# A change to a kernel

A Trainium2 kernel in raw Bass. Each change is traced through the code before it is run; then its result is given, and at the end why.

## The inputs

From the reference program:

~~~python
kernel_name = 'mk_adaln_d2_jaxref_r8_752c05'
~~~

The reference program's inputs, by name, type and shape:

~~~text
L0_attn_x: float32 [8, 512, 128]
L0_attn_in_proj_w: float32 [772, 128]
L0_attn_conv_w: float32 [512, 4]
L0_attn_conv_b: float32 [512]
L0_attn_dt_bias: float32 [4]
L0_attn_A_log: float32 [4]
L0_attn_D: float32 [4]
L0_attn_norm_w: float32 [256]
L0_attn_out_proj_w: float32 [128, 256]
L0_ffn_gate_w: float32 [8, 128]
L0_ffn_W1: float32 [8, 128, 128]
L0_ffn_b1: float32 [8, 128]
L0_ffn_W2: float32 [8, 128, 128]
L0_ffn_b2: float32 [8, 128]
L0_c: float32 [8, 128]
L0_wmod: float32 [128, 768]
L1_attn_Wq: float32 [128, 128]
L1_attn_bq: float32 [128]
L1_attn_Wk: float32 [128, 128]
L1_attn_bk: float32 [128]
L1_attn_Wv: float32 [128, 128]
L1_attn_bv: float32 [128]
L1_attn_Wo: float32 [128, 128]
L1_attn_bo: float32 [128]
L1_ffn_Wr: float32 [8, 128]
L1_ffn_br: float32 [8]
L1_ffn_W1: float32 [8, 512, 128]
L1_ffn_b1: float32 [8, 512]
L1_ffn_W2: float32 [8, 128, 512]
L1_ffn_b2: float32 [8, 128]
L1_ffn_gamma: float32 [128]
L1_ffn_beta: float32 [128]
L1_c: float32 [8, 128]
L1_wmod: float32 [128, 768]
~~~

## The kernel

This version passes the check below. Parts that the changes do not touch are left out, as marked.

~~~python
from contextlib import ExitStack
import concourse.bass as bass
from concourse import mybir
P = 128
F32 = mybir.dt.float32
F32R = mybir.dt.float32r
I32 = mybir.dt.int32
U32 = mybir.dt.uint32
ALU = mybir.AluOpType
ACT = mybir.ActivationFunctionType
AX = mybir.AxisListType
NB = 8
SEQ = 512
NC = SEQ // P
NT = NB * NC
D = 128
DI = 256
NH = 4
HD = DI // NH
NTAP = 4
NE = 8
FF = 512
NG = FF // P
EPS = 1e-5
CAP = int(1.25 * NB * SEQ / NE)
NTOK = NB * SEQ
REGION = NTOK + P
TILES = 2 * NTOK // P + NE
ROW = D + 4
class Chip:
    def __init__(self, nc, a, ctx):
        self.nc, self.a, self.ctx = nc, a, ctx
        self.bank = [ctx.enter_context(nc.psum_tensor(f"bank{i}", [P, 512], F32)) for i in range(8)]
        self.S = {}
        self.base = {}
        self.retired = []
        sb = lambda name, shape, dt=F32: ctx.enter_context(nc.sbuf_tensor(name, shape, dt))
# ... lines 38 to 52 left out
        self.queue = nc.dram_tensor("queue", (NE * REGION + NE * P, ROW), F32).ap()
        self.results = nc.dram_tensor("results", (2 * NTOK + 2 * NE * P, D), F32).ap()
# ... lines 55 to 60 left out
    def expert_weights(self, ctx):
        sb = lambda name, shape: ctx.enter_context(self.nc.sbuf_tensor(name, shape, F32))
        self.w1 = sb("w1", [P, NE, FF])
        self.w2 = sb("w2", [P, NE, NG, D])
        self.b1 = sb("b1", [P, NE, FF])
        self.b2 = sb("b2", [P, NE, D])
        self.gamma, self.beta = sb("gamma", [P, D]), sb("beta", [P, D])
        self.gg, self.gb = sb("gg", [P, NB, D]), sb("gb", [P, NB, D])
        self.starts, self.tile_rows, self.pad_at = sb("starts", [P, NE]), sb("tile_rows", [P, TILES]), sb("pad_at", [P, 1])
        self.pad_rows = sb("pad_rows", [P, 2 * NE, ROW])
    def sems(self, names, counting_on=()):
        for n in names:
            self.S[n] = self.ctx.enter_context(self.nc.semaphore(n))
        for n in counting_on:
            old, stands_at = self.retired.pop(0) if self.retired else (None, 0)
            self.S[n] = self.S[old] if old else self.ctx.enter_context(self.nc.semaphore(n))
            self.base[n] = stands_at
    def wait(self, e, name, n):
        if not isinstance(n, int) or n > 0:
            e.wait_ge(self.S[name], n + self.base[name] if name in self.base else n)
    def alone(self, e, s):
        if not isinstance(s, int):
            e.nop(nofuse=True)
def bc3(ap, n, m):
    return ap.rearrange("p (h o) -> p h o", o=1).broadcast_to([P, n, m])
def conditioning(nc, k, a, ctx, spare):
    x, ident, ones, mod, rows0, gate_rows = k.x, k.ident, k.ones, k.mod, k.rows0, k.gate_rows
    bank, S = k.bank, k.S
    k.sems(("c_in", "x_in", "aw_in", "c_tanh", "c_dve", "c_mm", "c_mod", "c_gate", "c_row_mm", "c_ev_a", "c_ev_d", "c_set"))
    sb = lambda name, shape, dt=F32: ctx.enter_context(nc.sbuf_tensor(name, shape, dt))
# ... lines 91 to 93 left out
    W = 2 * 6 * D
# ... lines 95 to 98 left out
    def start_sp(sp):
        for dst, key in ((cT[:], "cT"), (wmod, "wmod"), (pick, "pick"), (ident[:], "ident")):
            sp.dma_start(dst, a[key]).then_inc(S["c_in"], 16)
        sp.dma_start(x[:], a["x"].rearrange("b (c p) d -> p (b c) d", p=P)).then_inc(S["x_in"], 16)
        for dst, key in ((k.attn_w, "attn_w"), (k.attn_b, "attn_b"), (k.bv, "bv"), (k.bo, "bo"), (k.wr, "wr"), (k.br, "br"), (k.iota, "iota")):
            sp.dma_start(dst[:], a[key]).then_inc(S["aw_in"], 16)
    def start_pool(pool):
        nc.gpsimd.memset(k.half_neg[:], -0.5)
        nc.gpsimd.memset(k.eps[:], EPS)
        nc.gpsimd.memset(ones[:], 1.0).then_inc(S["c_set"], 1)
        pool.wait_ge(S["c_set"], 1)
    def start_act(act):
        ac = nc.scalar
# ... lines 112 to 114 left out
        for h in range(4):
            ac.activation(mrow[:, h // 2, 3 * (h % 2):3 * (h % 2) + 3, :].rearrange("b k d -> b (k d)"), bank[1 + h][0:NB, 0:3 * D],
                          ACT.Copy).then_inc(S["c_mod"], 1)
        for b in range(NB):
            act.wait_ge(S["c_row_mm"], 2 * b + 2)
            src = bank[2 + 2 * (b % 3)]
            ac.activation(gate_rows[:, 1, b, :], src[:, 0:D], ACT.Copy)
            ac.activation(k.moe_rows[:, b].rearrange("p k d -> p (k d)"), src[:, D:3 * D], ACT.Copy)
            ac.activation(gate_rows[:, 2, b, :], src[:, 3 * D:4 * D], ACT.Copy).then_inc(S["c_ev_a"], 1)
    def start_dve(dve):
        v = nc.vector
        n = [0]
        def step(ins):
            n[0] += 1
            ins.then_inc(S["c_dve"], 1)
            dve.wait_ge(S["c_dve"], n[0])
        dve.wait_ge(S["c_in"], 64)
        dve.wait_ge(S["c_tanh"], 1)
        step(v.tensor_scalar(cT[:], cT[:], 0.5, None, ALU.mult))
        step(v.scalar_tensor_tensor(out=cu[:], in0=cu[:], scalar=1.0, in1=cT[:], op0=ALU.add, op1=ALU.mult))
        dve.wait_ge(S["c_mod"], 4)
        gates = mrow[:, :, 2::3, :]
        step(v.tensor_scalar(sign, gates, 0.0, 2.0, ALU.is_ge, ALU.mult))
        step(v.tensor_scalar(size, gates, -1.0, None, ALU.mult))
        step(v.tensor_tensor(size, size, gates, ALU.max))
        step(v.tensor_scalar(size, size, 0.25, None, ALU.max))
        step(v.scalar_tensor_tensor(out=gates, in0=sign, scalar=1.0, in1=size, op0=ALU.subtract, op1=ALU.mult))
        step(v.tensor_scalar(mrow[:, :, 1::3, :], mrow[:, :, 1::3, :], 1.0, None, ALU.add))
        v.tensor_copy(mod[:].rearrange("p l k b -> p (l k b)"), bank[0][:, 0:12 * NB]).then_inc(S["c_gate"], 1)
        dve.wait_ge(S["c_gate"], 1)
        for l in range(2):
            for i in (1, 4):
                step(v.tensor_scalar(mod[:, l, i, :], mod[:, l, i, :], 1.0, None, ALU.add))
        for b in range(NB):
            dve.wait_ge(S["c_row_mm"], 2 * b + 1)
            src = bank[1 + 2 * (b % 3)]
            v.tensor_copy(rows0[:, b].rearrange("p k d -> p (k d)"), src[:, 0:3 * D])
            v.tensor_copy(gate_rows[:, 0, b, :], src[:, 3 * D:4 * D]).then_inc(S["c_ev_d"], 1)
    def start_pe(pe):
        t_ = nc.tensor
# ... lines 155 to 165 left out
        for b in range(NB):
# ... lines 167 to 170 left out
            t_.matmul(lo[:, 0:3 * D], pick[:, b, :], mrow[:, 0, 0:3, :].rearrange("b k d -> b (k d)"), start=True, stop=True)
            t_.matmul(lo[:, 3 * D:4 * D], pick[:, b, :], mrow[:, 0, 5, :], start=True, stop=True).then_inc(S["c_row_mm"], 1)
            t_.matmul(hi[:], pick[:, b, :], mrow[:, 1, 2:6, :].rearrange("b k d -> b (k d)"), start=True, stop=True).then_inc(S["c_row_mm"], 1)
    return start_sp, start_pool, start_act, start_dve, start_pe
def mixer(nc, chip, a):
    x, h_all, ident, mod, ones, lg, ix, rows0, bank, S = (
        chip.x, chip.h_all, chip.ident, chip.mod, chip.ones, chip.lg, chip.ix, chip.rows0, chip.bank, chip.S)
    half_neg, eps, wait, alone = chip.half_neg[:, 0:1], chip.eps[:, 0:1], chip.wait, chip.alone
    with ExitStack() as ctx:
        def sb(name, shape, dt=F32):
            return ctx.enter_context(nc.sbuf_tensor(name, shape, dt))
# ... lines 182 to 215 left out
        zs = sb("zs", [P, 2, NC, DI])
# ... lines 217 to 219 left out
        cum = sb("cum", [P, 2, NC * NH]); tot = sb("tot", [P, 2, NC * NH])
        xc = sb("xc", [P, 2, 4, P])
        xb = sb("xb", [P, 2, 3 * P])
        lt = sb("lt", [P, 2, 4 * P]); mt = sb("mt", [P, 2, 4 * P])
        xdt = sb("xdt", [P, 2, DI]); xdw = sb("xdw", [P, 2, DI]); xd = sb("xd", [P, 2, DI])
        state = sb("state", [P, DI]); state_d = sb("state_d", [P, DI])
        y1 = sb("y1", [P, DI]); y2 = sb("y2", [P, DI]); y3 = sb("y3", [P, DI])
        yz = sb("yz", [P, 2, DI]); ysq = sb("ysq", [P, DI]); ss = sb("ss", [P, 2, 1]); sse = sb("sse", [P, 2, 1]); rr = sb("rr", [P, 2, 1])
# ... lines 228 to 241 left out
        DVE_SETUP, POOL_SETUP = 3, 29
        FIRST, LAST = -9, NT + 3
        def slots(e, body):
            for s in range(FIRST, NC):
                body(s, s // NC, s % NC, lambda lag: 0 <= s - lag < NT)
            with e.Fori(1, NB - 3) as b:
                for c in range(NC):
                    body(b * NC + c, b, c, lambda lag: True)
            for s in range((NB - 3) * NC, LAST):
                body(s, s // NC, s % NC, lambda lag: 0 <= s - lag < NT)
        def slot_begins(e, s):
            for name in ("pe_slot", "act_slot", "dve_slot", "pool_slot"):
                wait(e, name, s - 2 - FIRST + 1)
        def hv(ap):
            return ap.rearrange("p (h o) -> p h o", h=NH)
        def bc3(ap, n, m):
            return ap.rearrange("p (h o) -> p h o", o=1).broadcast_to([P, n, m])
        @block.sync
        def _(sp):
            start_sp(sp)
            for dst, key in ((wstage[:, 0, :], "w_xbc"), (cwb, "conv_w"), (wz[:], "w_zdt"), (conv_b[:], "conv_b"), (dt_b[:], "dt_b"),
                             (a_log[:], "a_log"), (d_bc[:], "d_bc"), (norm_w[:], "norm_w"), (wo[:], "w_out"),
                             (gw[:], "gate_w"), (ident4[:], "ident4"), (sel[:], "sel"), (sel127[:], "sel127")):
                sp.dma_start(dst, a[key]).then_inc(S["w_in"], 16)
            sp.wait_ge(S["w_in"], 16 * 13)
            sp.wait_ge(S["aw_in"], 16 * 7)
        @block.gpsimd
        def _(pool):
# ... lines 270 to 272 left out
            def step(ins):
                n[0] += 1
                ins.then_inc(S["set_pool"], 1)
                pool.wait_ge(S["set_pool"], n[0])
# ... lines 277 to 294 left out
            def body(s, b, c, has):
# ... lines 296 to 302 left out
                if has(1):
                    cs = (c - 1) % 4
                    if cs in (1, 2):
                        wait(pool, "s_state", s - 1)
                        alone(pool, s)
                        q = b % 2
                        g.tensor_tensor(hv(state_d[:]), hv(state[:]),
                                        bc3(tot[:, q, cs * NH:cs * NH + NH], NH, HD), ALU.mult).then_inc(S["s_sd"], 1)
                    else:
                        pool.drain().then_inc(S["s_sd"], 1)
                if has(0):
                    p, q = c % 2, b % 2
                    wait(pool, "s_xb", s + 1)
                    wait(pool, "s_smm", s - 1)
                    wait(pool, "s_y3", s - 1)
                    g.tensor_tensor(xd[:, p, :], xb[:, p, 0:DI], d_bc[:], ALU.mult).then_inc(S["s_xd"], 1)
                    g.tensor_tensor(hv(xdt[:, p, :]), hv(xb[:, p, 0:DI]), bc3(dt[:, q, c * NH:c * NH + NH], NH, HD),
                                    ALU.mult).then_inc(S["s_xdt"], 1)
                    wait(pool, "s_xdt", s + 1)
                    wait(pool, "s_lt", s + 1)
                    g.tensor_tensor(hv(xdw[:, p, :]), hv(xdt[:, p, :]),
                                    lt[:, p, :].rearrange("p (h i) -> p h i", h=NH)[:, :, P - 1:P].broadcast_to([P, NH, HD]),
                                    ALU.mult).then_inc(S["s_xdw"], 1)
                if has(-9):
                    wait(pool, "ln1_xn", t + 1)
# ... lines 328 to 350 left out
                if has(3):
# ... lines 352 to 358 left out
                    g.tensor_copy(lg[:, t3, :], lgc[:, p, :])
                pool.drain().then_inc(S["pool_slot"], 1)
            slots(pool, body)
        @block.scalar
        def _(act):
# ... lines 364 to 368 left out
            def body(s, b, c, has):
# ... lines 370 to 382 left out
                    ac.activation(ct[:, q1, c, :], bank[1][:], ACT.Tanh, scale=0.5, bias=hconv_b[:, c:c + 1]).then_inc(S["f_t"], 1)
                tr = [has(-8), has(2), has(3)]
                if any(tr):
                    wait(act, "t_mm", s - FIRST + 1)
                if tr[0] and c == 0:
                    wait(act, "h_split", b + 2)
                if has(0):
                    wait(act, "s_tr", s + 1)
                    wait(act, "s_smm", s - 1)
                    ac.activation(xb[:, c % 2, :], bank[2][:, 0:3 * P], ACT.Copy).then_inc(S["s_xb"], 1)
                if tr[1]:
                    ac.activation(yt[:, c % 2, :], bank[7][:, P:P + DI], ACT.Copy).then_inc(S["t_y"], 1)
                if tr[0]:
                    ac.activation(h_new[:, c * P:c * P + P], bank[7][:, 0:P], ACT.Identity,
                                  scale=mod[:, 0, 1, bass.ds(b + 2, 1)], bias=mod[:, 0, 0, bass.ds(b + 2, 1)]).then_inc(S["h_staged"], 1)
                if tr[0] and c == 3:
                    wait(act, "h_staged", s + 9)
                    ac.activation(h_hi[:, 3:3 + SEQ], h_new[:], ACT.Copy).then_inc(S["h_split_hi"], 1)
                if tr[2]:
                    bb = b if c == 3 else b - 1
                    ac.activation(hc[:, (c + 1) % 2, :], bank[7][:, 3 * P:4 * P], ACT.Identity,
                                  scale=mod[:, 0, 4, bass.ds(bb, 1)], bias=mod[:, 0, 3, bass.ds(bb, 1)]).then_inc(S["t_h2"], 1)
                if has(-4) and c < 2:
                    k = 2 * c + 1
                    wait(act, "z_s", (b + 1) * 4 + k - 1)
                    wait(act, "z_mm", (b + 1) * 4 + k + 1)
                    ac.activation(zu[:, 1, :], bank[0][:, 0:DI], ACT.Copy, scale=0.5)
                    ac.activation(zt[:, 1, :], bank[0][:, 0:DI], ACT.Tanh, scale=0.5).then_inc(S["z_act"], 1)
                if has(-4) and c == 2:
# ... lines 412 to 419 left out
                if has(1):
                    wait(act, "s_yz", s)
                    wait(act, "s_ss", s - 1)
                    ac.activation(ysq[:], yz[:, (c + 1) % 2, :], ACT.Square, scale=1.0 / 16, accum_out=ss[:, (c + 1) % 2, :]).then_inc(S["s_ss"], 1)
                act.drain().then_inc(S["act_slot"], 1)
            slots(act, body)
        @block.vector
        def _(dve):
            start_dve(dve)
            dve.wait_ge(S["x_in"], 16)
            dve.wait_ge(S["c_ev_d"], NB)
            dve.wait_ge(S["c_row_mm"], 2 * NB)
            dve.wait_ge(S["c_row_mm"], 2 * NB)
            dve.wait_ge(S["c_row_mm"], 2 * NB)
            dve.wait_ge(S["c_row_mm"], 2 * NB)
            dve.wait_ge(S["c_row_mm"], 2 * NB)
            dve.wait_ge(S["c_dve"], 12)
            v = nc.vector
            n = [0]
            def step(ins):
                n[0] += 1
                ins.then_inc(S["set_dve"], 1)
                dve.wait_ge(S["set_dve"], n[0])
# ... lines 443 to 448 left out
            def count(n):
                return min(n, NT) if isinstance(n, int) else n
            def y_count(b, c):
                return 3 * b + c - 1 if c else 3 * b
            def body(s, b, c, has):
# ... lines 454 to 458 left out
                if has(-9):
                    v.bn_stats(st1[:, pn, :], x[:, s + 9, :]).then_inc(S["ln1_stats"], 1)
                wait(dve, "ln1_stats", count(s + 10))
                if has(0):
                    wait(dve, "f_t", b * 4 + 4)
                    wait(dve, "s_ymm", s - 1)
                    v.scalar_tensor_tensor(out=xc[:, p], in0=ct[:, b % 2, :, c * P:c * P + P], scalar=1.0,
                                           in1=cv[:, b % 2, :, c * P:c * P + P], op0=ALU.add, op1=ALU.mult).then_inc(S["s_xc"], 1)
                if has(-9):
                    v.bn_aggr(mv1[:, pn, :], st1[:, pn, :]).then_inc(S["ln1_mv"], 1)
                def z(i):
                    k = 2 * c + i
                    wait(dve, "z_act", (b + 1) * 4 + k + 1)
                    wait(dve, "s_yz", s - 1)
                    v.tensor_tensor(dtr[:, k * NH:k * NH + NH], bank[0][:, DI:DI + NH], dt_b[:], ALU.add).then_inc(S["z_dt"], 1)
                    v.scalar_tensor_tensor(out=zs[:, q1, k, :], in0=zt[:, i, :], scalar=1.0, in1=zu[:, i, :],
                                           op0=ALU.add, op1=ALU.mult).then_inc(S["z_s"], 1)
                if has(-4) and c < 2:
                    z(0)
                if has(-4) and c == 3:
                    wait(dve, "d_tr", b + 2)
                    alone(dve, s)
                    v.tensor_copy(da_t[:, q1, 1:P], bank[4][0:16, 257:384]).then_inc(S["d_tz"], 1)
                    v.tensor_tensor_scan(cum_t[:], bank[4][0:16, 256:384], zero16[:], 1.0, ALU.mult, ALU.add).then_inc(S["d_scan"], 1)
                if has(0):
                    wait(dve, "s_bc", s + 1)
                    v.tensor_tensor_scan(lt[:, p, :], bank[3][:], ident4[:], 0.0, ALU.mult, ALU.add).then_inc(S["s_lt"], 1)
                if has(-9):
                    wait(dve, "t_mm", s - 1 - FIRST + 1)
                    wait(dve, "ln1_rs", s + 10)
                    v.tensor_scalar(xn1[:, pn, :], x[:, s + 9, :], mv1[:, pn, 0:1], rs1[:, pn, :], ALU.subtract, ALU.mult).then_inc(S["ln1_xn"], 1)
                if has(0):
                    wait(dve, "s_lt", s + 1)
                    wait(dve, "s_g", s + 1)
                    wait(dve, "s_ymm", s - 1)
                    v.tensor_tensor(mt[:, p, :].rearrange("p (h i) -> p h i", h=NH), lt[:, p, :].rearrange("p (h i) -> p h i", h=NH),
                                    bank[6][:, DI:DI + P].rearrange("p (o i) -> p o i", o=1).broadcast_to([P, NH, P]),
                                    ALU.mult).then_inc(S["s_mt"], 1)
                if has(-8) and c == 3:
                    wait(dve, "h_split_hi", b + 3)
# ... lines 499 to 502 left out
                if has(-4) and c == 3:
                    wait(dve, "d_tr2", b + 2)
                    alone(dve, s)
                    v.tensor_copy(cum[:, q1, :], bank[4][:, 384:400]).then_inc(S["d_cum"], 1)
                if has(2):
                    wait(dve, "o_mm", s - 1)
                    wait(dve, "s_rr", s - 1)
                    v.scalar_tensor_tensor(out=x[:, s - 2, :], in0=bank[4][:, 0:P], scalar=rr[:, p, :], in1=x[:, s - 2, :],
                                           op0=ALU.mult, op1=ALU.add).then_inc(S["o_x"], 1)
                if has(1):
                    wait(dve, "s_smm", s)
                    wait(dve, "s_yz", s - 1)
                    wait(dve, "s_xd", s)
                    if cs:
                        alone(dve, s)
                        v.tensor_tensor(hv(y1[:]), hv(bank[5][:, DI:2 * DI]), bc3(cum[:, qs, cs * NH:cs * NH + NH], NH, HD), ALU.mult).then_inc(S["s_y1"], 1)
                    else:
                        v.tensor_tensor(y3[:], bank[5][:, 0:DI], xd[:, pn, :], ALU.add).then_inc(S["s_y3"], 1)
                wait(dve, "o_x", count(s - 1))
                if has(2):
                    alone(dve, s)
                    v.bn_stats(st2[:, p, :], x[:, s - 2, :]).then_inc(S["ln2_stats"], 1)
                if has(1):
                    wait(dve, "s_sd", s)
                    if cs in (1, 2):
                        v.tensor_tensor(state[:], state_d[:], bank[6][:, 0:DI], ALU.add).then_inc(S["s_state"], 1)
                    elif cs == 0:
                        wait(dve, "s_y3", s)
                        v.tensor_copy(state[:], bank[6][:, 0:DI]).then_inc(S["s_state"], 1)
                    if cs:
                        wait(dve, "s_y1", y_count(b, c))
                        v.tensor_tensor(y2[:], y1[:], bank[5][:, 0:DI], ALU.add).then_inc(S["s_y2"], 1)
                if has(-4) and c == 2:
                    wait(dve, "d_ln", b + 2)
                    v.scalar_tensor_tensor(out=dt[:, q1, :], in0=dtr[:], scalar=0.0, in1=dtl[:], op0=ALU.max, op1=ALU.add).then_inc(S["d_dt"], 1)
                wait(dve, "ln2_stats", count(s - 1))
                if has(2):
                    alone(dve, s)
                    v.bn_aggr(mv2[:, p, :], st2[:, p, :]).then_inc(S["ln2_mv"], 1)
                if has(1) and cs:
                    wait(dve, "s_y2", y_count(b, c))
                    v.tensor_tensor(y3[:], y2[:], xd[:, pn, :], ALU.add).then_inc(S["s_y3"], 1)
                if has(-4) and c == 3:
                    wait(dve, "d_mm", b + 2)
                    alone(dve, s)
                    v.tensor_copy(tot[:, q1, :], bank[4][:, 400:416]).then_inc(S["d_tot"], 1)
                if has(3):
                    wait(dve, "r_mm", s - 2)
                    v.tensor_copy(lgc[:, pn, :], bank[4][:, P:P + NE]).then_inc(S["r_lg"], 1)
                wait(dve, "r_lg", count(s - 2))
                if has(-4) and c == 2:
                    wait(dve, "d_dt", b + 2)
                    alone(dve, s)
                    v.tensor_tensor(dax[:], dt[:, q1, :], a_neg[:], ALU.mult).then_inc(S["d_dta"], 1)
                if has(1):
                    wait(dve, "s_y3", s)
                    wait(dve, "t_mm", s - 1 - FIRST + 1)
                    if isinstance(s, int):
                        v.tensor_tensor(yz[:, pn, :], y3[:], zs[:, qs, cs, :], ALU.mult).then_inc(S["s_yz"], 1)
                    else:
                        alone(dve, s)
                        v.tensor_tensor(yz[:, pn, :], y3[:], zs[:, qs, cs, :], ALU.mult).then_inc(S["s_yz"], 1)
                if has(3):
                    v.max(mx[:, pn, :], lgc[:, pn, :]).then_inc(S["r_mx"], 1)
                wait(dve, "r_mx", count(s - 2))
                wait(dve, "ln2_rs", count(s - 1))
                wait(dve, "t_mm", s - 1 - FIRST + 1)
                if has(2):
                    v.tensor_scalar(xn2[:, p, :], x[:, s - 2, :], mv2[:, p, 0:1], rs2[:, p, :], ALU.subtract, ALU.mult).then_inc(S["ln2_xn"], 1)
                if has(3):
                    v.max_index(mi[:, pn, :], mx[:, pn, :], lgc[:, pn, :]).then_inc(S["r_mi"], 1)
                if has(3):
                    wait(dve, "r_mi", s - 2)
                    v.tensor_copy(ix[:, s - 3, :], mi[:, pn, 0:2])
                if has(1) and cs == 3:
                    dve.drain().then_inc(S["s_state"], 1)
                dve.drain().then_inc(S["dve_slot"], 1)
            slots(dve, body)
        @block.tensor
        def _(pe):
            start_pe(pe)
            pe.wait_ge(S["c_ev_d"], NB)
# ... lines 585 to 588 left out
            def split3(dst, l_hi, l_lo, r_hi, r_lo, first, last):
                t_.matmul(dst, l_hi, r_hi, start=first, stop=False)
                t_.matmul(dst, l_lo, r_hi, start=False, stop=False)
                return t_.matmul(dst, l_hi, r_lo, start=False, stop=last)
            def body(s, b, c, has):
                slot_begins(pe, s)
                p, pn = c % 2, (c + 1) % 2
                q, q1 = b % 2, (b + 1) % 2
                def z(i):
                    k = 2 * c + i
                    wait(pe, "z_dt", (b + 1) * 4 + k)
                    split3(bank[0][:, 0:DI + NH], h_hi[:, 3 + k * P:3 + k * P + P], h_lo[:, 3 + k * P:3 + k * P + P],
                           wz_hi[:], wz_lo[:], True, True).then_inc(S["z_mm"], 1)
                if has(-4) and c == 0:
                    wait(pe, "h_split", b + 2)
                if has(-4) and c < 2:
                    z(0)
                if has(-4):
                    wait(pe, "f_t", s + 4)
                    for k in range(NTAP):
# ... lines 609 to 611 left out
                if has(-8) or has(2) or has(3):
                    for name, n in (("h_staged", s + 8), ("t_y", s - 2), ("t_h2", s - 3)):
                        wait(pe, name, min(n, NT) if isinstance(n, int) else n)
                    if has(2):
                        wait(pe, "s_yz", s - 1)
                        for k in range(2):
                            mm = t_.transpose(bank[7][:, P + k * P:2 * P + k * P], yz[:, p, k * P:k * P + P], ident[:])
# ... lines 619 to 621 left out
                    if has(-8):
                        wait(pe, "ln1_xn", s + 9)
                        mm = t_.transpose(bank[7][:, 0:P], xn1[:, p, :], ident[:])
                    mm.then_inc(S["t_mm"], 1)
                else:
                    pe.drain().then_inc(S["t_mm"], 1)
                if has(-4) and c == 3:
                    wait(pe, "d_da", b + 2)
# ... lines 630 to 632 left out
                if has(0):
                    wait(pe, "s_xc", s + 1)
                    wait(pe, "s_xb", s)
                    wait(pe, "s_lt", s)
                    wait(pe, "d_tz", b + 1)
                    for k in range(3):
                        mm = t_.transpose(bank[2][:, k * P:k * P + P], xc[:, p, k, :], ident[:])
                    mm.then_inc(S["s_tr"], 1)
                    for h in range(NH):
                        mm = t_.matmul(bank[3][:, h * P:h * P + P], sel[:, (c * NH + h) * P:(c * NH + h + 1) * P], da_t[:, q, :],
                                       start=True, stop=True)
                    mm.then_inc(S["s_bc"], 1)
                    wait(pe, "s_mt", s)
                    wait(pe, "s_state", s - 1)
                    t_.matmul(bank[6][:, DI:DI + P], xc[:, p, 2, :], xc[:, p, 3, :], start=True, stop=True).then_inc(S["s_g"], 1)
                if has(-4) and c < 2:
                    z(1)
                if has(-4) and c == 3:
                    wait(pe, "d_scan", b + 2)
                    alone(pe, s)
# ... lines 653 to 655 left out
                    wait(pe, "r_lg", s - 4 + 1)
                    if has(-4) and c == 3:
                        wait(pe, "d_cum", b + 2)
                    for k in range(2):
                        mm = t_.matmul(bank[4][:, 0:P], yt[:, p, k * P:k * P + P], wo8[:, b - 1 if c < 2 else b, k, :], start=(k == 0), stop=(k == 1))
                    mm.then_inc(S["o_mm"], 1)
                if has(1):
                    cs = (c - 1) % 4
                    wait(pe, "s_mt", s)
                    wait(pe, "s_xdt", s)
                    wait(pe, "s_y3", s - 1)
                    for h in range(NH):
                        mm = t_.matmul(bank[5][:, h * HD:h * HD + HD], mt[:, pn, h * P:h * P + P], xdt[:, pn, h * HD:h * HD + HD],
                                       start=True, stop=True)
                    if cs:
                        wait(pe, "s_state", s - 1)
                        mm = t_.matmul(bank[5][:, DI:2 * DI], xc[:, pn, 3, :], state[:], start=True, stop=True)
                    mm.then_inc(S["s_ymm"], 1)
                    if cs < 3:
                        wait(pe, "s_xdw", s)
                        if has(0):
                            wait(pe, "s_mt", s + 1)
                        t_.matmul(bank[6][:, 0:DI], xb[:, pn, DI:DI + P], xdw[:, pn, :], start=True, stop=True).then_inc(S["s_smm"], 1)
                    else:
                        pe.drain().then_inc(S["s_smm"], 1)
                if has(-4) and c == 3:
                    wait(pe, "d_cum", b + 2)
                    if has(2):
                        wait(pe, "o_x", s - 2 + 1)
                    t_.matmul(bank[4][:, 400:416], sel127[:], cum[:, q1, :], start=True, stop=True).then_inc(S["d_mm"], 1)
                if has(3):
                    wait(pe, "t_h2", s - 3 + 1)
                    wait(pe, "r_lg", s - 3)
                    wait(pe, "o_x", s - 2 + 1 if has(2) else s - 3 + 1)
                    if has(-4) and c == 3:
                        wait(pe, "d_tot", b + 2)
                    t_.matmul(bank[4][:, P:P + NE], hc[:, pn, :], gw[:], start=True, stop=True).then_inc(S["r_mm"], 1)
                pe.drain().then_inc(S["pe_slot"], 1)
            slots(pe, body)
    chip.retired = [(n, NT) for n in (
# ... lines 696 to 699 left out
def l0_experts(nc, k, a):
    x, h_all, ones, lg, ix, bank, S = k.x, k.h_all, k.ones, k.lg, k.ix, k.bank, k.S
    wait, alone = k.wait, k.alone
    k.sems(("g_step", "g_cnt", "g_flag", "g_in", "g_sh", "g_exp", "g_comb", "g_hmm", "g_hev", "g_ymm", "g_acc", "g_gated", "g_x"))
    with ExitStack() as ctx:
        sb = lambda name, shape, dt=F32: ctx.enter_context(nc.sbuf_tensor(name, shape, dt))
# ... lines 706 to 711 left out
        def any_expert_kept(e):
            e.wait_ge(S["g_flag"], 1)
            return e.value_load(flag[0:1, 0:1], min_val=0, max_val=1) != 0
        @block.vector
        def _(dve):
            v = nc.vector
            n = [0]
            def step(ins):
                n[0] += 1
                ins.then_inc(S["g_step"], 1)
                dve.wait_ge(S["g_step"], n[0])
# ... lines 723 to 731 left out
            with dve.If(any_expert_kept(dve)):
                step(v.tensor_reduce(peak[:], lg[:], AX.X, ALU.max))
                v.tensor_tensor(ex[:], lg[:], bc3(peak[:], NT, NE), ALU.subtract).then_inc(S["g_sh"], 1)
                dve.wait_ge(S["g_exp"], 1)
                step(v.tensor_reduce(total[:], ex[:], AX.X, ALU.add))
# ... lines 737 to 759 left out
        def _(sp):
            with sp.If(any_expert_kept(sp)):
                for dst, key in ((w1, "g_w1"), (w2, "g_w2"), (b1, "g_b1"), (b2, "g_b2")):
                    sp.dma_start(dst[:], a[key]).then_inc(S["g_in"], 16)
                sp.wait_ge(S["g_in"], 64)
# ... lines 765 to 768 left out
                def sequence(b):
                    wait(pool, "g_acc", (b + 1) * NE * NC)
                    wait(pool, "g_x", b)
                    alone(pool, b)
                    for c in range(NC):
                        ins = g.tensor_tensor(gated[:, c, :], acc[:, 0, c, :], k.gate_rows[:, 0, b, :], ALU.mult)
                    ins.then_inc(S["g_gated"], 1)
                    wait(pool, "g_gated", b + 1)
                    alone(pool, b)
                    g.tensor_tensor(x[:, bass.ds(b * NC, NC), :], x[:, bass.ds(b * NC, NC), :], gated[:], ALU.add).then_inc(S["g_x"], 1)
# ... lines 779 to 788 left out
                def sequence(b):
                    for e in range(NE):
                        wait(act, "g_hmm", b * NE + e + 1)
                        alone(act, b)
                        ac.activation(ht[:, e % 2, :], bank[e % 2][:], ACT.Relu, bias=b1[:, e:e + 1]).then_inc(S["g_hev"], 1)
# ... lines 794 to 803 left out
                def hidden(b, e):
                    wait(pe, "g_hev", b * NE + e)
                    t_.matmul(bank[e % 2][:], w1[:, e, :], h_all[:, b, :], start=True, stop=True).then_inc(S["g_hmm"], 1)
                def sequence(b):
                    hidden(b, 0)
                    for e in range(NE):
                        wait(pe, "g_hev", b * NE + e + 1)
                        wait(pe, "g_acc", (b * NE + e) * NC)
                        for c in range(NC):
                            y = bank[4 + e % 2][:, c * P:c * P + P]
                            t_.matmul(y, ht[:, e % 2, c * P:c * P + P], w2[:, e, :], start=True, stop=False)
                            mm = t_.matmul(y, ones[0:1, :], b2[:, e, :], start=False, stop=True)
                        mm.then_inc(S["g_ymm"], 1)
                        if e + 1 < NE:
                            hidden(b, e + 1)
# ... lines 819 to 821 left out
def attention(nc, k, a):
    x, h_all, ident, mod, lg, bank, S = k.x, k.h_all, k.ident, k.mod, k.lg, k.bank, k.S
    wait, alone = k.wait, k.alone
# ... lines 825 to 829 left out
    with ExitStack() as ctx:
        sb = lambda name, shape, dt=F32: ctx.enter_context(nc.sbuf_tensor(name, shape, dt))
# ... lines 832 to 850 left out
        def run(e, body):
            body(-1, True, False, False, False)
            body(0, True, True, False, False)
            body(1, True, True, True, False)
            body(2, True, True, True, True)
            with e.Fori(3, NB - 1) as s:
                body(s, True, True, True, True)
            body(NB - 1, False, True, True, True)
            body(NB, False, False, True, True)
            body(NB + 1, False, False, False, True)
        def rows(s):
            return bass.ds(s * NC, NC)
        @block.sync
        def _(sp):
            for dst, key in ((dest[:], "dest"), (tri[:], "tri"), (k.filled[:], "queue_starts")):
                sp.dma_start(dst, a[key]).then_inc(S["l_in"], 16)
            sp.wait_ge(S["l_in"], 48)
            for dst, key in ((k.gamma, "gamma"), (k.beta, "beta"), (k.pad_rows, "pad_rows"), (k.starts, "queue_starts"), (k.tile_rows, "tile_rows"), (k.pad_at, "pad_at"),
                             (k.w1, "w1"), (k.b1, "b1"), (k.w2, "w2"), (k.b2, "b2")):
                sp.dma_start(dst[:], a[key]).then_inc(S["l_in"], 16)
            sp.wait_ge(S["l_in"], 16 * 13)
            sp.dma_start(k.queue[NE * REGION:, :].rearrange("(e p) r -> p e r", p=P), k.pad_rows[:, NE:, :]).then_inc(S["l_in"], 16)
            sp.wait_ge(S["l_in"], 16 * 14)
# ... lines 874 to 923 left out
        def _(act):
            ac = nc.scalar
            act.wait_ge(S["a_set"], 1)
            def body(s, A, B, C, Q):
# ... lines 928 to 930 left out
                if C:
                    wait(act, "ot_mm", s)
                    ac.activation(oT[:], bank[0][:], ACT.Copy).then_inc(S["ot_ev"], 1)
                if B:
                    wait(act, "q_mm", s + 1)
# ... lines 936 to 938 left out
                if Q:
                    wait(act, "b_row", s - 1)
                    alone(act, s)
                    ac.activation(row[:, :, 1, 0:D], row[:, :, 0, 0:D], ACT.Copy)
                    ac.activation(h4_rows[:, rows(s - 2), :], row[:, :, 0, 0:D], ACT.Copy).then_inc(S["b_rows"], 1)
                for c in range(NC):
                    if B:
# ... lines 946 to 959 left out
        def _(dve):
# ... lines 961 to 964 left out
            def body(s, A, B, C, Q):
# ... lines 966 to 1010 left out
                if B:
                    for c in range(NC):
                        wait(dve, "p_t", NC * s + c + 1)
                        v.tensor_copy(pt[:, :, c * P:c * P + P], bank[7 if c % 2 == 0 else 3][:].rearrange("p (k q) -> p k q", k=NC)).then_inc(S["p_ev"], 1)
                    wait(dve, "op_x", NC * s)
                    alone(dve, s)
# ... lines 1017 to 1019 left out
                    def step(ins):
                        n[0] = n[0] + 1
                        ins.then_inc(S["q_step"], 1)
                        wait(dve, "q_step", n[0])
# ... lines 1024 to 1137 left out
def l1_experts(nc, k, a, out):
    x, ident, bank, S, filled, w1, w2, b1, b2 = k.x, k.ident, k.bank, k.S, k.filled, k.w1, k.w2, k.b1, k.b2
    wait, alone = k.wait, k.alone
    UN = 8
# ... lines 1142 to 1146 left out
    with ExitStack() as ctx:
        sb = lambda name, shape, dt=F32: ctx.enter_context(nc.sbuf_tensor(name, shape, dt))
# ... lines 1149 to 1158 left out
        def rounds(e, body):
            for s in range(-2, UN):
                body(s, s % UN, s // UN, lambda lag: 0 <= s - lag < TILES)
            with e.Fori(1, TILES // UN - 1) as i:
                for c in range(UN):
                    body(i * UN + c, c, i, lambda lag: True)
            for s in range(TILES - UN, TILES + 1):
                body(s, s % UN, s // UN, lambda lag: 0 <= s - lag < TILES)
        def expert(e, t):
            at = tile_e[0:1, t:t + 1] if isinstance(t, int) else tile_e[0:1, bass.ds(t, 1)]
            return e.value_load(at, min_val=0, max_val=NE - 1)
# ... lines 1170 to 1174 left out
            def load(t, c, rnd):
                wait(sp, f"y_out{c}", 16 * rnd)
                at = tile_at[0:1, t:t + 1] if isinstance(t, int) else tile_at[0:1, bass.ds(t, 1)]
                r = sp.value_load(at, min_val=0, max_val=(NE * REGION + NE * P) - P)
                sp.dma_start(xg[:, c, :], k.queue[bass.ds(r, P), :]).then_inc(S[f"tile_in{c}"], 16)
# ... lines 1180 to 1188 left out
            def bring(b, par, rnd):
                wait(sp, "s_2", NC * (b - 1))
                for i in range(2):
                    sp.dma_start(yy[:, par, i], rv[:, i, bass.ds(b * NC, NC), :]).then_inc(S[f"y_in{par}"], 16)
            def send(b):
                wait(sp, "f_x2", b + 1)
                sp.dma_start(ov[:, bass.ds(b * NC, NC), :], x[:, bass.ds(b * NC, NC), :]).then_inc(S["e_out"], 16)
# ... lines 1196 to 1227 left out
            def scale(i, par):
                b = 2 * i + par
                wait(pool, "f_mv", NC * (b + 1))
                wait(pool, "f_rs", b)
                wait(pool, "f_n", b - 1)
                g.tensor_tensor(ve[:], mv[:, par].rearrange("p c t -> p (c t)")[:, 1::2], k.eps[:], ALU.add).then_inc(S["f_ve"], 1)
                wait(pool, "f_ve", b + 1)
                g.tensor_tensor(rs[:, par, :], ve[:], k.half_neg[:], ALU.pow).then_inc(S["f_rs"], 1)
            def join(i, par):
                b = 2 * i + par
                wait(pool, "f_n", b + 1)
                wait(pool, "f_x2", b)
                alone(pool, i)
                g.tensor_tensor(ng[:], nn[:], gg[:, b, :].rearrange("p (o d) -> p o d", o=1).broadcast_to([P, NC, D]), ALU.mult).then_inc(S["f_g"], 1)
                wait(pool, "f_g", b + 1)
                alone(pool, i)
                g.tensor_tensor(x[:, bass.ds(b * NC, NC), :], x[:, bass.ds(b * NC, NC), :], ng[:], ALU.add).then_inc(S["f_x2"], 1)
# ... lines 1245 to 1256 left out
            def tile(s, c, i, has):
                p = c % 2
                if has(-2):
                    wait(act, "x_t", s + 3)
                    wait(act, "h_mm", s + 1)
                    ac.activation(xt[:, p, :], bank[p][:, 0:P], ACT.Copy).then_inc(S["x_ev"], 1)
                if has(0):
                    wait(act, "ht_mm", s + 1)
                    wait(act, "y_mm", s - 1)
                    ac.activation(ht[:, p, :], bank[4 + p][:], ACT.Relu).then_inc(S["ht_ev"], 1)
# ... lines 1267 to 1271 left out
            def step(ins):
                n[0] += 1
                ins.then_inc(S["e_step"], 1)
                dve.wait_ge(S["e_step"], n[0])
# ... lines 1276 to 1330 left out
            def norm(i, par):
                b = 2 * i + par
                wait(dve, "f_rs", b + 1)
                wait(dve, "f_g", b)
                for c in range(NC):
                    ins = v.tensor_scalar(nn[:, c, :], tgt[:, par, c, :], mv[:, par, c, 0:1], rs[:, par, c:c + 1], ALU.subtract, ALU.mult)
                ins.then_inc(S["f_n"], 1)
# ... lines 1338 to 1376 left out
def build_program(nc, a, out):
    with ExitStack() as ctx:
        k = Chip(nc, a, ctx)
        mixer(nc, k, a)
        l0_experts(nc, k, a)
        with ExitStack() as weights:
            k.expert_weights(weights)
            attention(nc, k, a)
            l1_experts(nc, k, a, out)
def _layouts(i):
# ... lines 1387 to 1402 left out
    return {
# ... lines 1404 to 1411 left out
        "a_log": rep(np.tile(i["L0_attn_A_log"], NC)),
# ... lines 1413 to 1416 left out
        "ident": eye, "ident4": f(np.tile(eye, (1, NC))), "sel": f(sel.reshape(16, 16 * P)), "sel127": sel127,
# ... lines 1418 to 1435 left out
def kernel(**inputs):
# ... lines 1437 to 1442 left out
    for name, v in _layouts({n: _np.asarray(v) for n, v in inputs.items()}).items():
        arrays["in_" + name] = v
        args[name] = nc.dram_tensor("in_" + name, v.shape, _mybir.dt.from_np(v.dtype), kind="ExternalInput").ap()
    out = nc.dram_tensor("out_x", (NB, SEQ, D), F32, kind="ExternalOutput").ap()
# ... lines 1447 to 1450 left out
~~~

## The check

Each version is built for the chip and then run in the instruction-level simulator with its race detector on. The run must end, and the outputs must be finite and agree with the reference within bounds. A version can fail by a data race, a semaphore race, a deadlock, NaN or inf, wrong values, a read of memory that it has not written, or a refusal by the build. The simulator fills memory that was never written with NaN and refuses most reads of bytes that still belong to an earlier tile. The race detector takes semaphore waits and drains, with what follows from them, as order. Queue order serves between TensorE's matmuls and transposes, except in the row-tile case below; on another engine it does not order a compute instruction's write after an earlier compute instruction's read, whatever the distance. It also counts as data races, when nothing orders them, two engines on one PSUM bank and 32-partition quadrant, reads included; two matmuls from different row tiles of one tiling mode into one bank and quadrant; and two Pool instructions in which different Q7 cores both read or both write the same 16 partitions, the cores being counted from each operand's start partition. A wait on an engine's compute instruction covers its earlier compute instructions. Most reads of SBUF or PSUM bytes last written under another tensor's name are refused, padding included.

## Change 1, to the kernel above

~~~diff
--- before.py
+++ after.py
@@ -386,10 +386,6 @@
                     wait(act, "t_mm", s - FIRST + 1)
                 if tr[0] and c == 0:
                     wait(act, "h_split", b + 2)
-                if has(0):
-                    wait(act, "s_tr", s + 1)
-                    wait(act, "s_smm", s - 1)
-                    ac.activation(xb[:, c % 2, :], bank[2][:, 0:3 * P], ACT.Copy).then_inc(S["s_xb"], 1)
                 if tr[1]:
                     ac.activation(yt[:, c % 2, :], bank[7][:, P:P + DI], ACT.Copy).then_inc(S["t_y"], 1)
                 if tr[0]:
@@ -402,6 +398,10 @@
                     bb = b if c == 3 else b - 1
                     ac.activation(hc[:, (c + 1) % 2, :], bank[7][:, 3 * P:4 * P], ACT.Identity,
                                   scale=mod[:, 0, 4, bass.ds(bb, 1)], bias=mod[:, 0, 3, bass.ds(bb, 1)]).then_inc(S["t_h2"], 1)
+                if has(0):
+                    wait(act, "s_tr", s + 1)
+                    wait(act, "s_smm", s - 1)
+                    ac.activation(xb[:, c % 2, :], bank[2][:, 0:3 * P], ACT.Copy).then_inc(S["s_xb"], 1)
                 if has(-4) and c < 2:
                     k = 2 * c + 1
                     wait(act, "z_s", (b + 1) * 4 + k - 1)
@@ -428,6 +428,9 @@
             start_dve(dve)
             dve.wait_ge(S["x_in"], 16)
             dve.wait_ge(S["c_ev_d"], NB)
+            dve.wait_ge(S["c_row_mm"], 2 * NB)
+            dve.wait_ge(S["c_row_mm"], 2 * NB)
+            dve.wait_ge(S["c_row_mm"], 2 * NB)
             dve.wait_ge(S["c_row_mm"], 2 * NB)
             dve.wait_ge(S["c_row_mm"], 2 * NB)
             dve.wait_ge(S["c_row_mm"], 2 * NB)
@@ -480,6 +483,38 @@
                     alone(dve, s)
                     v.tensor_copy(da_t[:, q1, 1:P], bank[4][0:16, 257:384]).then_inc(S["d_tz"], 1)
                     v.tensor_tensor_scan(cum_t[:], bank[4][0:16, 256:384], zero16[:], 1.0, ALU.mult, ALU.add).then_inc(S["d_scan"], 1)
+                if has(1):
+                    wait(dve, "s_smm", s)
+                    wait(dve, "s_yz", s - 1)
+                    wait(dve, "s_xd", s)
+                    if cs:
+                        alone(dve, s)
+                        v.tensor_tensor(hv(y1[:]), hv(bank[5][:, DI:2 * DI]), bc3(cum[:, qs, cs * NH:cs * NH + NH], NH, HD), ALU.mult).then_inc(S["s_y1"], 1)
+                    else:
+                        v.tensor_tensor(y3[:], bank[5][:, 0:DI], xd[:, pn, :], ALU.add).then_inc(S["s_y3"], 1)
+                if has(1):
+                    wait(dve, "s_sd", s)
+                    if cs in (1, 2):
+                        v.tensor_tensor(state[:], state_d[:], bank[6][:, 0:DI], ALU.add).then_inc(S["s_state"], 1)
+                    elif cs == 0:
+                        wait(dve, "s_y3", s)
+                        v.tensor_copy(state[:], bank[6][:, 0:DI]).then_inc(S["s_state"], 1)
+                    if cs:
+                        wait(dve, "s_y1", y_count(b, c))
+                        v.tensor_tensor(y2[:], y1[:], bank[5][:, 0:DI], ALU.add).then_inc(S["s_y2"], 1)
+                    if cs == 3:
+                        dve.drain().then_inc(S["s_state"], 1)
+                if has(1) and cs:
+                    wait(dve, "s_y2", y_count(b, c))
+                    v.tensor_tensor(y3[:], y2[:], xd[:, pn, :], ALU.add).then_inc(S["s_y3"], 1)
+                if has(1):
+                    wait(dve, "s_y3", s)
+                    wait(dve, "t_mm", s - 1 - FIRST + 1)
+                    if isinstance(s, int):
+                        v.tensor_tensor(yz[:, pn, :], y3[:], zs[:, qs, cs, :], ALU.mult).then_inc(S["s_yz"], 1)
+                    else:
+                        alone(dve, s)
+                        v.tensor_tensor(yz[:, pn, :], y3[:], zs[:, qs, cs, :], ALU.mult).then_inc(S["s_yz"], 1)
                 if has(0):
                     wait(dve, "s_bc", s + 1)
                     v.tensor_tensor_scan(lt[:, p, :], bank[3][:], ident4[:], 0.0, ALU.mult, ALU.add).then_inc(S["s_lt"], 1)
@@ -509,29 +544,10 @@
                     wait(dve, "s_rr", s - 1)
                     v.scalar_tensor_tensor(out=x[:, s - 2, :], in0=bank[4][:, 0:P], scalar=rr[:, p, :], in1=x[:, s - 2, :],
                                            op0=ALU.mult, op1=ALU.add).then_inc(S["o_x"], 1)
-                if has(1):
-                    wait(dve, "s_smm", s)
-                    wait(dve, "s_yz", s - 1)
-                    wait(dve, "s_xd", s)
-                    if cs:
-                        alone(dve, s)
-                        v.tensor_tensor(hv(y1[:]), hv(bank[5][:, DI:2 * DI]), bc3(cum[:, qs, cs * NH:cs * NH + NH], NH, HD), ALU.mult).then_inc(S["s_y1"], 1)
-                    else:
-                        v.tensor_tensor(y3[:], bank[5][:, 0:DI], xd[:, pn, :], ALU.add).then_inc(S["s_y3"], 1)
                 wait(dve, "o_x", count(s - 1))
                 if has(2):
                     alone(dve, s)
                     v.bn_stats(st2[:, p, :], x[:, s - 2, :]).then_inc(S["ln2_stats"], 1)
-                if has(1):
-                    wait(dve, "s_sd", s)
-                    if cs in (1, 2):
-                        v.tensor_tensor(state[:], state_d[:], bank[6][:, 0:DI], ALU.add).then_inc(S["s_state"], 1)
-                    elif cs == 0:
-                        wait(dve, "s_y3", s)
-                        v.tensor_copy(state[:], bank[6][:, 0:DI]).then_inc(S["s_state"], 1)
-                    if cs:
-                        wait(dve, "s_y1", y_count(b, c))
-                        v.tensor_tensor(y2[:], y1[:], bank[5][:, 0:DI], ALU.add).then_inc(S["s_y2"], 1)
                 if has(-4) and c == 2:
                     wait(dve, "d_ln", b + 2)
                     v.scalar_tensor_tensor(out=dt[:, q1, :], in0=dtr[:], scalar=0.0, in1=dtl[:], op0=ALU.max, op1=ALU.add).then_inc(S["d_dt"], 1)
@@ -539,9 +555,6 @@
                 if has(2):
                     alone(dve, s)
                     v.bn_aggr(mv2[:, p, :], st2[:, p, :]).then_inc(S["ln2_mv"], 1)
-                if has(1) and cs:
-                    wait(dve, "s_y2", y_count(b, c))
-                    v.tensor_tensor(y3[:], y2[:], xd[:, pn, :], ALU.add).then_inc(S["s_y3"], 1)
                 if has(-4) and c == 3:
                     wait(dve, "d_mm", b + 2)
                     alone(dve, s)
@@ -554,14 +567,6 @@
                     wait(dve, "d_dt", b + 2)
                     alone(dve, s)
                     v.tensor_tensor(dax[:], dt[:, q1, :], a_neg[:], ALU.mult).then_inc(S["d_dta"], 1)
-                if has(1):
-                    wait(dve, "s_y3", s)
-                    wait(dve, "t_mm", s - 1 - FIRST + 1)
-                    if isinstance(s, int):
-                        v.tensor_tensor(yz[:, pn, :], y3[:], zs[:, qs, cs, :], ALU.mult).then_inc(S["s_yz"], 1)
-                    else:
-                        alone(dve, s)
-                        v.tensor_tensor(yz[:, pn, :], y3[:], zs[:, qs, cs, :], ALU.mult).then_inc(S["s_yz"], 1)
                 if has(3):
                     v.max(mx[:, pn, :], lgc[:, pn, :]).then_inc(S["r_mx"], 1)
                 wait(dve, "r_mx", count(s - 2))
@@ -574,8 +579,6 @@
                 if has(3):
                     wait(dve, "r_mi", s - 2)
                     v.tensor_copy(ix[:, s - 3, :], mi[:, pn, 0:2])
-                if has(1) and cs == 3:
-                    dve.drain().then_inc(S["s_state"], 1)
                 dve.drain().then_inc(S["dve_slot"], 1)
             slots(dve, body)
         @block.tensor
@@ -599,6 +602,23 @@
                     wait(pe, "z_dt", (b + 1) * 4 + k)
                     split3(bank[0][:, 0:DI + NH], h_hi[:, 3 + k * P:3 + k * P + P], h_lo[:, 3 + k * P:3 + k * P + P],
                            wz_hi[:], wz_lo[:], True, True).then_inc(S["z_mm"], 1)
+                if has(1):
+                    cs = (c - 1) % 4
+                    wait(pe, "s_mt", s)
+                    wait(pe, "s_xdt", s)
+                    wait(pe, "s_y3", s - 1)
+                    for h in range(NH):
+                        mm = t_.matmul(bank[5][:, h * HD:h * HD + HD], mt[:, pn, h * P:h * P + P], xdt[:, pn, h * HD:h * HD + HD],
+                                       start=True, stop=True)
+                    if cs:
+                        wait(pe, "s_state", s - 1)
+                        mm = t_.matmul(bank[5][:, DI:2 * DI], xc[:, pn, 3, :], state[:], start=True, stop=True)
+                    mm.then_inc(S["s_ymm"], 1)
+                    if cs < 3:
+                        wait(pe, "s_xdw", s)
+                        t_.matmul(bank[6][:, 0:DI], xb[:, pn, DI:DI + P], xdw[:, pn, :], start=True, stop=True).then_inc(S["s_smm"], 1)
+                    else:
+                        pe.drain().then_inc(S["s_smm"], 1)
                 if has(-4) and c == 0:
                     wait(pe, "h_split", b + 2)
                 if has(-4) and c < 2:
@@ -643,7 +663,7 @@
                                        start=True, stop=True)
                     mm.then_inc(S["s_bc"], 1)
                     wait(pe, "s_mt", s)
-                    wait(pe, "s_state", s - 1)
+                    wait(pe, "s_state", s)
                     t_.matmul(bank[6][:, DI:DI + P], xc[:, p, 2, :], xc[:, p, 3, :], start=True, stop=True).then_inc(S["s_g"], 1)
                 if has(-4) and c < 2:
                     z(1)
@@ -659,25 +679,6 @@
                     for k in range(2):
                         mm = t_.matmul(bank[4][:, 0:P], yt[:, p, k * P:k * P + P], wo8[:, b - 1 if c < 2 else b, k, :], start=(k == 0), stop=(k == 1))
                     mm.then_inc(S["o_mm"], 1)
-                if has(1):
-                    cs = (c - 1) % 4
-                    wait(pe, "s_mt", s)
-                    wait(pe, "s_xdt", s)
-                    wait(pe, "s_y3", s - 1)
-                    for h in range(NH):
-                        mm = t_.matmul(bank[5][:, h * HD:h * HD + HD], mt[:, pn, h * P:h * P + P], xdt[:, pn, h * HD:h * HD + HD],
-                                       start=True, stop=True)
-                    if cs:
-                        wait(pe, "s_state", s - 1)
-                        mm = t_.matmul(bank[5][:, DI:2 * DI], xc[:, pn, 3, :], state[:], start=True, stop=True)
-                    mm.then_inc(S["s_ymm"], 1)
-                    if cs < 3:
-                        wait(pe, "s_xdw", s)
-                        if has(0):
-                            wait(pe, "s_mt", s + 1)
-                        t_.matmul(bank[6][:, 0:DI], xb[:, pn, DI:DI + P], xdw[:, pn, :], start=True, stop=True).then_inc(S["s_smm"], 1)
-                    else:
-                        pe.drain().then_inc(S["s_smm"], 1)
                 if has(-4) and c == 3:
                     wait(pe, "d_cum", b + 2)
                     if has(2):
~~~

### Trace

1. Hunks in order.
- ACT: the `xb` copy (bank 2, `s_xb`) moves below the `yt`, `h_new`, `h_hi` and `hc` copies.
- DVE prologue: three more `c_row_mm` waits at 2 * NB.
- DVE body: all lag-1 work (`y1`, `state`, `y2`, `y3`, `yz`; banks 5, 6; `s_y1`, `s_state`, `s_y2`, `s_y3`, `s_yz`) moves above the `lt` scan. The cs == 3 drain on `s_state` moves with it.
- PE: lag-1 matmuls (banks 5, 6; `s_ymm`, `s_smm`) move to the top of the slot. `wait(pe, "s_mt", s + 1)` goes, and the wait before `s_g` becomes `s_state` s.

2. Counts. In slot s the lag-0 semaphores end at s+1 and the lag-1 semaphores at s. s=0: no lag-1 work, and `s_state` 0 emits no wait. s=1: `s_mt` 1, `s_xdt` 1, `s_y3` 0; cs=0; `s_xdw` 1. s=10 (b=2, c=2, cs=1): `s_mt` 10, `s_y3` 9, `s_state` 9. s=32: lag-0 work is absent, cs=3, and the drain brings `s_smm` to 32. `y_count` for c=0 is 3b and otherwise 3b+c-1, matching three increments per batch.

3. Does PE's new head close a cycle? It needs only values from slot s-1: `mt`, `xdt`, `xdw`, `y3`, `state`. DVE then needs `s_smm` s and `s_sd` s. Pool's `s_sd` needs `s_state` s-1. PE's `s_g` needs `s_state` s, which DVE now gives before its `s_bc` and `s_g` waits. DVE's `z(0)` and `d_tr` waits sit above the moved block, but PE reaches those matmuls after a head fed only by earlier slots. No cycle is found.

4. ACT order: `t_mm` of slot s precedes `s_tr` in PE, so the copies placed first cannot wait on `xb`. The `h_staged` wait is on ACT's own increment. PE's next transposes into bank 2 still wait `s_xb` s. Pool merely receives `s_xb` s+1 later.

5. Bank 6, with the `s_mt` s+1 wait gone: could the state product meet DVE's read of `bank[6][:, DI:DI + P]`? The product now precedes this slot's `s_g`; the last such read is slot s-1's, covered by `s_mt` s. DVE reads columns 0:DI after `s_smm` s, and PE's next write there, `s_g`, waits `s_state` s. For cs=0 the head has no `s_state` wait, yet PE passed `s_state` s-1 before slot s-1's `s_g`.

6. Bank 5: DVE reads it after `s_smm` s, a later PE instruction than `ymm`; the cs=3 drain serves likewise. The next overwrite waits `s_y3` s, issued after `y2` has completed through `s_y2`.

7. `state`: PE's read ends before `s_smm` s, Pool's before `s_sd` s, and both are waited before the write. `xdw[p]` and `xdt[p]` are rewritten after `s_smm` s-1; `xd[p]` after `s_y3` s-1; `xc[p]` and `mt[p]` after `s_ymm` s-1.

8. Does an early `s_yz` or `s_y3` lose cover that late DVE reads had? PE's `s_yz` s-1 used to follow slot s-1's `lgc` read of bank 4. At c=3, PE transposes into bank 4 after `d_da`. That value rests on `dax`, written at c=2 after `wait(dve, "r_lg", ...)`; its producer is left out, but the transpose consumes this quantity. The `o_mm` matmul has its own `r_lg` s-3; `d_mm` and `r_mm` wait on `o_x`.

9. Does `rr` suffer? DVE reads `rr[:, p]` in slot s-1, and the slot-s value goes into the same parity. It is derived from `ss`, hence from `s_yz` s, issued after DVE passed its slot s-1 `o_x` wait. That orders it. Pool's printed uses after `s_y3` touch only `xd`, `xdt` and, behind `s_lt` s+1, `lt`.

10. DVE's own reuse: `y1`, `y2`, `y3` are rewritten after `s_yz` s-1. `yz[pn]` has `t_mm` of slot s-1 for PE, and the slot s-2 completion for ACT's Square. `lt[p]` was last read in slot s-2. `zs` entry 3 is read at c=0 and overwritten at c=1 behind `s_yz` s-1. `cum` is written at c=3 and read from the second slot after. `cs` and `qs` were already used unlocally, so they come from the left-out head of the body.

11. The extra `c_row_mm` waits repeat a value PE reaches. In the loop PE's first matmul now follows seven register waits and no nop; how waits are packed is unseen, so it stays a small doubt.

12. Weighing: nothing printed fails. The riskiest access is the bank 6 state product beside `s_g` and `mt`, closed by `s_mt` s and `s_state` s. The forecast is a pass.

Verdict before the run: it passes the check (chance of passing: 85 in 100).

### Result

The version passed the check.

## Why change 1 passed

A near version deadlocked:

~~~text
DeadlockException: Deadlock detected!
simulate(): machine quiescent with 25 timeline(s) still parked — deadlock:
  core 0 I-1294: parked on SemWait { wait: SyncWait { sync_type: semaphore, id: 133, ant_name: Some("z_mm"), wait_mode: sem_ge_imm, wait_value: Some(8), wait_reg: None }, receive_overhead_ns: 8 }
  core 0 I-2096: parked on SemWait { wait: SyncWait { sync_type: semaphore, id: 152, ant_name: Some("s_g"), wait_mode: sem_ge_imm, wait_value: Some(2), wait_reg: None }, receive_overhead_ns: 7 }
  core 0 I-313: parked on SemWait { wait: SyncWait { sync_type: semaphore, id: 168, ant_name: Some("s_ss"), wait_mode: sem_ge_imm, wait_value: Some(1), wait_reg: None }, receive_overhead_ns: 35 }
[cut]
~~~

From that version to this one (the hunks that bear on the fault; 3 others are left out):

~~~diff
--- before.py
+++ after.py
@@ -483,4 +484,36 @@
                     v.tensor_copy(da_t[:, q1, 1:P], bank[4][0:16, 257:384]).then_inc(S["d_tz"], 1)
                     v.tensor_tensor_scan(cum_t[:], bank[4][0:16, 256:384], zero16[:], 1.0, ALU.mult, ALU.add).then_inc(S["d_scan"], 1)
+                if has(1):
+                    wait(dve, "s_smm", s)
+                    wait(dve, "s_yz", s - 1)
+                    wait(dve, "s_xd", s)
+                    if cs:
+                        alone(dve, s)
+                        v.tensor_tensor(hv(y1[:]), hv(bank[5][:, DI:2 * DI]), bc3(cum[:, qs, cs * NH:cs * NH + NH], NH, HD), ALU.mult).then_inc(S["s_y1"], 1)
+                    else:
+                        v.tensor_tensor(y3[:], bank[5][:, 0:DI], xd[:, pn, :], ALU.add).then_inc(S["s_y3"], 1)
+                if has(1):
+                    wait(dve, "s_sd", s)
+                    if cs in (1, 2):
+                        v.tensor_tensor(state[:], state_d[:], bank[6][:, 0:DI], ALU.add).then_inc(S["s_state"], 1)
+                    elif cs == 0:
+                        wait(dve, "s_y3", s)
+                        v.tensor_copy(state[:], bank[6][:, 0:DI]).then_inc(S["s_state"], 1)
+                    if cs:
+                        wait(dve, "s_y1", y_count(b, c))
+                        v.tensor_tensor(y2[:], y1[:], bank[5][:, 0:DI], ALU.add).then_inc(S["s_y2"], 1)
+                    if cs == 3:
+                        dve.drain().then_inc(S["s_state"], 1)
+                if has(1) and cs:
+                    wait(dve, "s_y2", y_count(b, c))
+                    v.tensor_tensor(y3[:], y2[:], xd[:, pn, :], ALU.add).then_inc(S["s_y3"], 1)
+                if has(1):
+                    wait(dve, "s_y3", s)
+                    wait(dve, "t_mm", s - 1 - FIRST + 1)
+                    if isinstance(s, int):
+                        v.tensor_tensor(yz[:, pn, :], y3[:], zs[:, qs, cs, :], ALU.mult).then_inc(S["s_yz"], 1)
+                    else:
+                        alone(dve, s)
+                        v.tensor_tensor(yz[:, pn, :], y3[:], zs[:, qs, cs, :], ALU.mult).then_inc(S["s_yz"], 1)
                 if has(0):
                     wait(dve, "s_bc", s + 1)
@@ -512,27 +545,8 @@
                     v.scalar_tensor_tensor(out=x[:, s - 2, :], in0=bank[4][:, 0:P], scalar=rr[:, p, :], in1=x[:, s - 2, :],
                                            op0=ALU.mult, op1=ALU.add).then_inc(S["o_x"], 1)
-                if has(1):
-                    wait(dve, "s_smm", s)
-                    wait(dve, "s_yz", s - 1)
-                    wait(dve, "s_xd", s)
-                    if cs:
-                        alone(dve, s)
-                        v.tensor_tensor(hv(y1[:]), hv(bank[5][:, DI:2 * DI]), bc3(cum[:, qs, cs * NH:cs * NH + NH], NH, HD), ALU.mult).then_inc(S["s_y1"], 1)
-                    else:
-                        v.tensor_tensor(y3[:], bank[5][:, 0:DI], xd[:, pn, :], ALU.add).then_inc(S["s_y3"], 1)
                 wait(dve, "o_x", count(s - 1))
                 if has(2):
                     alone(dve, s)
                     v.bn_stats(st2[:, p, :], x[:, s - 2, :]).then_inc(S["ln2_stats"], 1)
-                if has(1):
-                    wait(dve, "s_sd", s)
-                    if cs in (1, 2):
-                        v.tensor_tensor(state[:], state_d[:], bank[6][:, 0:DI], ALU.add).then_inc(S["s_state"], 1)
-                    elif cs == 0:
-                        wait(dve, "s_y3", s)
-                        v.tensor_copy(state[:], bank[6][:, 0:DI]).then_inc(S["s_state"], 1)
-                    if cs:
-                        wait(dve, "s_y1", y_count(b, c))
-                        v.tensor_tensor(y2[:], y1[:], bank[5][:, 0:DI], ALU.add).then_inc(S["s_y2"], 1)
                 if has(-4) and c == 2:
                     wait(dve, "d_ln", b + 2)
@@ -577,6 +580,4 @@
                     wait(dve, "r_mi", s - 2)
                     v.tensor_copy(ix[:, s - 3, :], mi[:, pn, 0:2])
-                if has(1) and cs == 3:
-                    dve.drain().then_inc(S["s_state"], 1)
                 dve.drain().then_inc(S["dve_slot"], 1)
             slots(dve, body)
~~~

The change could most easily have hung at PE's new `wait(pe, "s_state", s)` before the `s_g` matmul. It asks for a state count that DVE produces in the same slot, where the old wait asked for `s - 1`. The passing version holds because DVE's lag-1 block, with its `s_state` increments, now stands above `wait(dve, "s_g", s + 1)`.

In the near version that block was still below the `s_g` wait. Its message fits slot s = 1 on two waits:
- `s_g` at value 2 is DVE's `s + 1`.
- `z_mm` at value 8 is ACT's `(b + 1) * 4 + k + 1` with b = 0, k = 3. PE's `z(1)` is issued after `s_g`.

PE's own wait falls in the cut part. It is likely `s_state` at 1, which only DVE's `state` copy, behind the `s_g` wait, could give. The parked `s_ss` at 1 follows: ACT's Square needs `yz`, which sat later still.

Now PE's head needs only earlier slots' values, so `s_smm` 1 arrives, DVE raises `s_state` to 1, PE issues `s_g`, and DVE's later wait is met. At cs == 3 the moved drain does the same job. The deciding rule comes from the code: an in-order queue must not place a producer behind a wait that depends on it. The prologue's repeated `c_row_mm` wait asks for a value already required.

On a chip. No chip run of this version is shown, and a pass in the simulator leaves that open.

The trace in hindsight. The forecast was right. Step 3 decided it: `s_state` s is given "before its `s_bc` and `s_g` waits", exactly what the near version lacked.

Step 5 is false in "PE's next write there, `s_g`": `s_g` writes DI:DI + P (256 to 383); the next write to 0:DI is the following state product. The bank-level wait it cites still holds.

Step 9 is false in "touch only": after its `s_y3` wait Pool also reads `xb`, `d_bc` and `dt` and writes `xdw`. `xb` has the `s_xb` wait and `xdw` the `s_smm` s-1 wait, so the conclusion stands.

Step 10 is false in "read from the second slot after": `cum` written at c = 3 is first read on DVE, in the printed code, by `y1` at c = 2, three slots later. The ordering stands.

Step 8 rested partly on left-out producers of `d_da`, and step 10 on a left-out head of the body. The pass settles the doubt in step 11 about seven waits without a nop, for this build and simulator.

To carry over. When a wait is tightened from the previous slot's count to the current slot's, check that the engine raising that count does so before any of its own waits on what the tightened wait now holds back, in every case, drains included.
